# A change to a kernel

A Trainium2 kernel in raw Bass. Each change is traced through the code before it is run; then its result is given, and at the end why.

## The inputs

From the reference program:

~~~python
kernel_name = 'mk_xattn_ffn_d1_seqx_r8_1ece05'
~~~

The reference program's inputs, by name, type and shape:

~~~text
x: float32 [16, 256, 128]
ctx_768: float32 [16, 64, 96]
L0_xattn_Wq: float32 [128, 128]
L0_xattn_bq: float32 [128]
L0_xattn_Wk: float32 [96, 128]
L0_xattn_bk: float32 [128]
L0_xattn_Wv: float32 [96, 128]
L0_xattn_bv: float32 [128]
L0_xattn_Wo: float32 [128, 128]
L0_xattn_bo: float32 [128]
L0_ffn_gate_w: float32 [64, 128]
L0_ffn_gate_bias: float32 [64]
L0_ffn_eg_w: float32 [64, 64, 128]
L0_ffn_eu_w: float32 [64, 64, 128]
L0_ffn_ed_w: float32 [64, 128, 64]
L0_ffn_sg_w: float32 [128, 128]
L0_ffn_su_w: float32 [128, 128]
L0_ffn_sd_w: float32 [128, 128]
~~~

## The kernel

This version passes the check below. Parts that the changes do not touch are left out, as marked.

~~~python
from contextlib import ExitStack
import numpy as np
import concourse.bass as bass
from concourse import mybir
F32 = mybir.dt.float32
BF16 = mybir.dt.bfloat16
I32 = mybir.dt.int32
U32 = mybir.dt.uint32
ALU = mybir.AluOpType
ACT = mybir.ActivationFunctionType
AX = mybir.AxisListType
P = 128
B = 16
TPB = 2
TOK = TPB * P
KV = 64
D = 128
DC = 96
NH = 16
DH = D // NH
HP = NH // 2
VW = 32
PARTS = 3
BIAS_STEPS = 1 + PARTS ** 2
RG = 4
HR = NH // RG
CHUNK = 2 * TOK
E = 64
INTER = 64
G = 8
TOPK = 6
QUAD = 4
SLOTS = 4
YS_SLOTS = 4
U = P // 2
MOST_OPENED = TOK // U
HALVES = P // U
PAGES = (2 * E + B * TOK * TOPK // U) // HALVES
SPLIT = B - 4
SPLIT_UNITS = E + SPLIT * TOK * TOPK // U
NQ = PAGES // QUAD
OLD_PAGES = SPLIT_UNITS // HALVES
NEW_PAGES = PAGES - OLD_PAGES
HELD = E // (HALVES * QUAD)
SPLIT_QUAD = SPLIT_UNITS // HALVES // QUAD
UNIT_TILES = (SPLIT_UNITS - E + P - 1) // P
CODES = HALVES * P // (HALVES * QUAD)
FILL = B * TOK * TOPK // P // B
OLD_FILLS = 1 + OLD_PAGES // FILL
FILLS = OLD_FILLS + 1 + NEW_PAGES // FILL
FIRST_SUM = (E // HALVES + FILL) // QUAD + 4
STORE_BEHIND = SLOTS + 2
FIRST_STORE = FIRST_SUM + 2 * TPB + STORE_BEHIND
GATHERS_A_QUAD = TOPK // 2
FIRST_BEAT = FIRST_SUM - 6
LANDED_AT = FIRST_SUM - 3
MOST_A_QUAD = 4
SHARED_FIRST = 2
CODES_AT = 2
SHARED_AT = FIRST_SUM - 3
SCALE = 1.0 / float(np.sqrt(DH))
EPS = 1e-5
BIG = 3.0e38
TAKEN = -1.0e38
ROUTE_STEPS = 18
PLACE_STEPS = 19
VBUFS = 3
X_PIECES = ((0, 1), (1, 2), (2, 4), (4, 8), (8, 12), (12, 16))
CTX_PIECES = ((0, 1), (1, 2), (2, 6), (6, 16))
UPFRONT = 5
MADE = 9
XN2_SLOTS = 6
A_BATCH = TPB * TOPK
SENT_A_TURN = 10
HELD_BACK = 5
def build(nc, x, ctx_cols, wq, bq, wk, bk, wv, bv, wo, bo, gate_cols, gate_bias, expert_gu, expert_d, shared_gu, shared_d, out, old_pages, new_pages, old_results, new_results):
    with ExitStack() as ctx:
        def sb(name, shape, dt=F32):
            return ctx.enter_context(nc.sbuf_tensor(name, shape, dt))
        def ps(name, cols):
            return ctx.enter_context(nc.psum_tensor(name, [P, cols], F32))
        def sem(name):
            return ctx.enter_context(nc.semaphore(name))
        bank_s = ps("bank_s", RG * CHUNK)
        bank_q = ps("bank_q", 512)
        bank_o = ps("bank_o", 512)
        bank_r = ps("bank_r", 512)
        bank_w = ps("bank_w", 512)
# ... lines 89 to 97 left out
        xb = sb("xb", [P, B * TPB, D])
        ident = sb("ident", [P, P])
        before = sb("before", [P, P])
# ... lines 101 to 111 left out
        wo_s = sb("wo_s", [D, D])
# ... lines 113 to 120 left out
        bias_h = sb("bias_h", [P, TPB * D], BF16)
        row_h = sb("row_h", [P, P], BF16)
# ... lines 123 to 134 left out
        st2 = sb("st2", [P, TPB, 6])
# ... lines 136 to 146 left out
        o_t = sb("o_t", [P, TOK])
# ... lines 148 to 210 left out
        st1_done, mv1_done, st2_done, mv2_done = sem("st1_done"), sem("mv1_done"), sem("st2_done"), sem("mv2_done")
# ... lines 212 to 220 left out
        wo_done, x2_done = sem("wo_done"), sem("x2_done")
# ... lines 222 to 240 left out
        def line(ap):
            return ap.rearrange("(a n) -> a n", a=1)
        def col(ap):
            return ap.rearrange("(p a) -> p a", a=1)
        def pages_before(b):
            return (E if b < SPLIT else 2 * E) // HALVES + FILL * (b + 1)
        def quads_before(b):
            return pages_before(b) // QUAD
        def fills_before(b):
            if b < SPLIT:
                return 1 + (pages_before(b) - OLD_PAGES % FILL + FILL - 1) // FILL
            return OLD_FILLS + 1 + (pages_before(b) - OLD_PAGES - NEW_PAGES % FILL + FILL - 1) // FILL
        def quad_in(both, q):
            new = q >= SPLIT_QUAD
            at = q - SPLIT_QUAD if new else q
            return both[new][at:at + 1, :, :, :]
        def held(q):
            for start in (0, SPLIT_QUAD):
                if start <= q < start + HELD:
                    return HALVES * QUAD * (q - start)
            return None
        def read_before(q):
            return sum(held(i) is None for i in range(q))
        def code_of(q, half):
            n = q - HELD if q < SPLIT_QUAD else UNIT_TILES * (CODES // HALVES) + q - SPLIT_QUAD - HELD
            return codes[0:1, HALVES * n + half:HALVES * n + half + 1]
        def shared_of(q):
            b, odd = divmod(q - SHARED_AT, 2)
            b += SHARED_FIRST
            return (b, odd) if SHARED_FIRST <= b < B else (None, None)
        def on(n):
            return 0 <= n < B
        def norms(b):
            return slice(0 if on(b + 3) else TPB, 2 * TPB if on(b - 2) else TPB)
        def any_norm(b):
            return on(b + 3) or on(b - 2)
        FIRST_BODY, BODIES_END = -3, B + 3
        def filling(b):
            return 1 <= b <= 2
        block = ctx.enter_context(nc.Block())
        @block.sync
        def _(sp):
            def load_x(i):
                part = slice(TPB * X_PIECES[i][0], TPB * X_PIECES[i][1])
                sp.dma_start(xb[:, part, :], x_v[:, part, :]).then_inc(x_in[i], 16)
            def load_ctx(i):
                part = slice(CTX_PIECES[i][0], CTX_PIECES[i][1])
                sp.dma_start(ctx_t[:, part, :], ctx_cols[:, part, :]).then_inc(ctx_in[i], 16)
            def load_experts(w):
                part = slice(4 * w, 4 * w + 4)
                sp.dma_start(w_gu[:, part, :], expert_gu[:, part, :]).then_inc(experts_in, 16)
                sp.dma_start(w_d[0:INTER, part, :], expert_d[:, part, :]).then_inc(experts_in, 16)
                last = w == B - 1
                sp.dma_start(w_d[INTER:2 * INTER, 4 * w:4 * w + 4 - last, :], expert_d[:, 4 * w + 1:4 * w + 5 - last, :]).then_inc(experts_in, 16)
                if last:
                    sp.dma_start(w_d[INTER:2 * INTER, E - 1:E, :], expert_d[:, 0:1, :]).then_inc(experts_in, 16)
            def prefill(k):
                new = k >= OLD_FILLS
                pages, i = (new_pages, k - OLD_FILLS) if new else (old_pages, k)
                first = (NEW_PAGES if new else OLD_PAGES) % FILL
                start = 0 if i == 0 else (first + (i - 1) * FILL) * P
                rows = first if i == 0 else FILL
                if k > 0:
                    sp.wait_ge(prefilled, 16 * k)
                sp.dma_start(pages[start:start + rows * P, :].rearrange("(p r) h -> p (r h)", p=P),
                             empty[:, 0:rows, :].rearrange("p r h -> p (r h)")).then_inc(prefilled, 16)
            load_x(0)
            load_ctx(0)
# ... lines 309 to 330 left out
            def pages_complete(batches):
                for i in range(XN2_SLOTS):
                    sp.wait_ge(scattered[i], 16 * A_BATCH * ((batches - i + XN2_SLOTS - 1) // XN2_SLOTS))
            def store_results(q):
                j = q % SLOTS
                sp.wait_ge(y_ready, q + 1)
                sp.dma_start(quad_in(results_v, q).rearrange("a p g h -> (a p) g h"), y_s[j][:, :, :]).then_inc(y_out[j], 16)
            def store(b):
                sp.wait_ge(summed, TPB * (b + 1))
                sp.dma_start(out_v[:, b * TPB:(b + 1) * TPB, :], xb[:, b * TPB:(b + 1) * TPB, :]).then_inc(out_done, 16)
            stored = 0
            for q in range(NQ):
# ... lines 343 to 361 left out
        def _(pool):
            pool.memset(ident[:, :], 0.0).then_inc(zeroed, 1)
            pool.memset(head_mask[:, :], 1.0).then_inc(zeroed, 1)
            pool.wait_ge(zeroed, 2)
# ... lines 366 to 380 left out
            pool.iota(iota_e[:, :], [[1, E]], base=0, channel_multiplier=0,
                      allow_small_or_imprecise_dtypes=True).then_inc(made, 1)
            pool.iota(base2[:, :], [[U, E]], base=U, channel_multiplier=0,
                      allow_small_or_imprecise_dtypes=True).then_inc(made, 1)
            pool.iota(unit[:, :], [[P, UNIT_TILES]], base=E, channel_multiplier=1,
                      allow_small_or_imprecise_dtypes=True).then_inc(made, 1)
            for i in range(VBUFS):
                pool.memset(v_s[i][:, :, :], 0.0).then_inc(values_zeroed, 1)
            def inverse_deviations(b):
                part = norms(b)
                pool.wait_ge(ve_done, b + 4)
                if b >= FIRST_BODY + 2:
                    if on(b + 3):
                        pool.wait_ge(xn_ready, TPB * (b + 2))
                    if b >= 4:
                        pool.wait_ge(xn2_ready, TPB * (b - 3))
                pool.tensor_tensor(rstd[b % 2][:, part], ve[:, part], minus_half[:, part], ALU.pow).then_inc(rstd_done, 1)
            def scatter(n, t, k):
                if t == 0 and k == 0:
                    pool.wait_ge(place_ready, n + 1)
                    pool.wait_ge(xn2_ready, TPB * (n + 1))
                    pool.wait_ge(prefilled, 16 * fills_before(n))
                pool.indirect_dma_start(out=(new_pages if n >= SPLIT else old_pages)[:, :], out_offset=bass.IndirectOffsetOnAxis(
                    ap=place_i[:, TPB * n + t, k:k + 1], axis=0), in_=xn2[n % XN2_SLOTS][:, t, :],
                    in_offset=None).then_inc(scattered[n % XN2_SLOTS], 16)
            def sent_by(b):
                return max(0, SENT_A_TURN * (b - 2) - HELD_BACK)
            def scatters(first, after):
                for i in range(first, after):
                    n, place = divmod(i, A_BATCH)
                    scatter(n, place // TOPK, place % TOPK)
            def beat(q, part):
                if q >= NQ:
                    return
                if part == 0:
                    pool.wait_ge(act_ready, q + 1)
                elif part == 1:
                    pool.wait_ge(pxt_ready, min(q + 2, NQ))
                elif part == 2:
                    pool.wait_ge(h_ready, HALVES * (q + 1))
                else:
                    pool.wait_ge(y_ready, q)
# ... lines 423 to 450 left out
            def gather_beat(step):
                late, late_part = divmod(step, MOST_A_QUAD)
                q, part = divmod(step, GATHERS_A_QUAD)
                if LANDED_AT + late > FIRST_BEAT + q:
                    beat(LANDED_AT + late, late_part)
                else:
                    beat(FIRST_BEAT + q, (0, 2, 3)[part])
            def gather(n):
                landed = quads_before(n // TPB)
                done = (new_results[0:(landed - SPLIT_QUAD) * QUAD * P, :] if n // TPB >= SPLIT
                        else old_results[0:landed * QUAD * P, :])
                if n % TPB == 0:
                    for j in range(SLOTS):
# ... lines 464 to 466 left out
                for k in range(TOPK):
                    gather_beat(TOPK * n + k)
                    pool.indirect_dma_start(out=ys[n % YS_SLOTS][:, k, :], out_offset=None, in_=done,
                                            in_offset=bass.IndirectOffsetOnAxis(ap=place_i[:, n, k:k + 1], axis=0)
                                            ).then_inc(ys_in[n % YS_SLOTS], 16)
            for n in range(TPB * B):
                gather(n)
        @block.scalar
        def _(act):
            for dst, src in ((wq_s, wq), (wk_s, wk)):
                act.dma_start(dst[:, :], src).then_inc(proj_in, 16)
            for dst, src in ((bq_s, bq), (bk_s, bk)):
                act.dma_start(dst[:, :], col(src)).then_inc(qk_bias_in, 16)
            act.dma_start(wo_s[:, :], wo).then_inc(out_in, 16)
            act.dma_start(bv_s[:, :], col(bv)).then_inc(out_in, 16)
            act.dma_start(bo_s[:, :], line(bo).to_broadcast([P, D])).then_inc(out_in, 16)
            act.dma_start(gb_s[:, :], line(gate_bias).to_broadcast([P, E])).then_inc(gate_in, 16)
            def copy(dst, src):
                return act.activation(dst, src, ACT.Copy)
            def transposed_x(n):
                act.wait_ge(xt_done, n + 1)
                copy(xn_t[:, :], bank_q[:, 0:TOK]).then_inc(xts_ready, 1)
            def evacuate_qk(n):
                act.wait_ge(qkv_done, n + 1)
                act.activation(q_t[n % 2][:, :], bank_q[:, 0:TOK], ACT.Identity, bias=bqs_s[:, 0:1], scale=SCALE).then_inc(q_ready, 1)
                for i in range(HR):
                    act.activation(k_exp[n % 2][:, i * KV:(i + 1) * KV], bank_q[:, TOK:TOK + KV], ACT.Identity,
                                   bias=bkm_s[:, i:i + 1], scale=mask_r[:, i:i + 1]).then_inc(kexp_ready, 1)
            def transposed_x2(n):
                act.wait_ge(x2t_done, n + 1)
                copy(x_all[:, n * TOK:(n + 1) * TOK], bank_r[:, 0:TOK]).then_inc(x2t_ready, 1)
            def exps(b):
                if b > 0:
                    act.wait_ge(pv_done, b)
                for c in range(RG):
                    act.wait_ge(chunk_done, RG * b + c + 1)
                    act.activation(p_t[:, c, :], chunk[c], ACT.Exp).then_inc(p_ready, 1)
            def copy_raw(b):
                act.wait_ge(pv_done, b + 1)
                copy(o_raw[:, :, :].rearrange("p s q -> p (s q)"), bank_o[:, :]).then_inc(raw_ready, 1)
            def transposed_o(b):
                act.wait_ge(ot_done, b + 1)
                copy(o_t[:, :], bank_o[:, 0:TOK]).then_inc(ot_ready, 1)
            def half_tanh(n):
                act.wait_ge(logit_done, n + 1)
                act.activation(sig[:, :, :].rearrange("p t e -> p (t e)"), bank_r[:, TOK:TOK + TPB * E], ACT.Tanh,
                               scale=0.5).then_inc(sig_ready, 1)
            def evacuate_v(n):
                if n >= VBUFS:
                    act.wait_ge(pv_done, n - VBUFS + 1)
                for h in range(2):
                    rows = slice(h * KV, (h + 1) * KV)
                    copy(v_s[n % VBUFS][rows, :, h * (DH + 1):h * (DH + 1) + DH],
                         bank_q[rows, TOK + KV:TOK + KV + D].rearrange("p (a h d) -> p a h d", h=2, d=DH)[
                             :, :, h, :]).then_inc(vblk_ready, 1)
            def normalise(n, tile, dst, side, at, done):
                act.wait_ge(nmr_done, at + 4)
                for t in range(TPB):
                    c = tile + t
                    act.activation(dst[:, t, :], xb[:, TPB * n + t, :], ACT.Identity, bias=nmr[side][:, c:c + 1],
                                   scale=rstd[side][:, c:c + 1]).then_inc(done, 1)
            def normalise_x(n, side):
                normalise(n, 0, xn, side, n - 3, xn_ready)
            def normalise_x2(n, side):
                if n >= XN2_SLOTS:
                    act.wait_ge(scattered[n % XN2_SLOTS], 16 * A_BATCH * (n // XN2_SLOTS))
                normalise(n, TPB, xn2[n % XN2_SLOTS], side, n + 2, xn2_ready)
            def copy_ranks(n):
                act.wait_ge(ranks_done, n + 1)
                act.wait_ge(placed, PLACE_STEPS * n)
                copy(ranks[:, :, :].rearrange("p a e -> p (a e)"), bank_r[:, 0:(TPB + 1) * E]).then_inc(ranks_ready, 1)
            def body(b):
                side = b % 2
                if filling(b):
                    if on(b - 3):
                        copy_ranks(b - 3)
                    if on(b - 2):
                        normalise_x2(b - 2, side)
                    transposed_x(b + 2)
                    if on(b - 2):
                        transposed_x2(b - 2)
                    copy_raw(b - 1)
                    if on(b - 2):
                        half_tanh(b - 2)
                    transposed_o(b - 1)
                    exps(b)
                    evacuate_qk(b + 2)
                else:
                    if on(b + 2):
                        transposed_x(b + 2)
                    if on(b - 1):
                        copy_raw(b - 1)
                    if on(b - 3):
                        copy_ranks(b - 3)
                    if on(b - 2):
                        normalise_x2(b - 2, side)
                    if on(b - 2):
                        transposed_x2(b - 2)
                    if on(b):
                        exps(b)
                    if on(b - 2):
                        half_tanh(b - 2)
                    if on(b + 2):
                        evacuate_qk(b + 2)
                    if on(b - 1):
                        transposed_o(b - 1)
                if on(b + 2):
                    evacuate_v(b + 2)
                if on(b + 3):
                    normalise_x(b + 3, side)
            body(FIRST_BODY)
            act.wait_ge(dve_made, 2)
            act.wait_ge(values_zeroed, VBUFS)
            body(FIRST_BODY + 1)
            for b in range(FIRST_BODY + 2, BODIES_END):
                body(b)
            def page_x(q):
                act.wait_ge(pxt_done, q + 1)
                copy(pxt[q % 2][:, :], xt_ps[q % 2]).then_inc(pxt_ready, 1)
            def page_result(q):
                j = q % SLOTS
                act.wait_ge(y_done, q + 1)
                if q >= SLOTS:
                    act.wait_ge(y_out[j], 16 * (q // SLOTS))
                copy(y_s[j][:, :, :], y_ps[q % 2][:, :].rearrange("p (g h) -> p g h", g=QUAD)).then_inc(y_ready, 1)
            upper_experts = {}
            def fetch_gu_upper(q):
                act.wait_ge(codes_ready, 1)
                v = nc.values_load(code_of(q, 1), engines=(mybir.EngineType.Activation,), min_val=0,
                                   max_val=E ** QUAD - 1,
                                   skip_runtime_bounds_check_because="it packs four results of max_index over E experts")
                upper_experts[q] = [(v // E ** g) % E for g in range(QUAD)]
                if q >= 2:
                    act.wait_ge(gu_done, q - 1)
                for g, e in enumerate(upper_experts[q]):
                    copied = copy(gu_now[q % 2][:, g, 1, :], w_gu[:, bass.ds(e, 1), :].rearrange("p e i -> p (e i)"))
                copied.then_inc(gu_upper, 1)
            def fetch_d_upper(q):
                if q >= 3:
                    act.wait_ge(y_done, q - 2)
                for g, e in enumerate(upper_experts.pop(q)):
                    copied = copy(d_now[q % 3][INTER:2 * INTER, g, :],
                                  w_d[INTER:2 * INTER, bass.ds((e + (E - 1)) % E, 1), :].rearrange("p e h -> p (e h)"))
                copied.then_inc(d_upper, 1)
            def quad(q):
# ... lines 612 to 625 left out
            def shared(b):
                act.wait_ge(sh_in, b + 1)
                if b >= 2:
                    act.wait_ge(sh_ready, b - 1)
                act.activation(sh_act[b % 2][:, :], sh_bank[b % 2][:, 0:TOK], ACT.Silu).then_inc(sh_silu, 1)
# ... lines 631 to 638 left out
        def _(dve):
# ... lines 640 to 647 left out
            for g in range(QUAD):
                if g == 0:
                    dve.tensor_copy(digits[:, :, :], digit_at[:, :, 0, :]).then_inc(digits_made, 1)
                else:
                    dve.wait_ge(digits_made, g)
                    dve.scalar_tensor_tensor(out=digits[:, :, :], in0=digit_at[:, :, g, :], scalar=float(E ** g), in1=digits[:, :, :],
                                             op0=ALU.mult, op1=ALU.add).then_inc(digits_made, 1)
            for j in range(2):
                dve.memset(h_t[j][:, :, :, :], 0.0).then_inc(h_zeroed, 1)
# ... lines 657 to 661 left out
            for u in range(2):
                dve.tensor_reduce(mask_r[:, 2 * u:2 * u + 2], head_mask[:, :].rearrange("p (r u v) -> p u v r", r=RG, u=2)[:, 1 - u, :, :],
                                  AX.X, ALU.add).then_inc(masks_made, 1)
            dve.wait_ge(masks_made, 2)
            for u in range(2):
# ... lines 667 to 671 left out
            def x_tile(i):
                return xb[:, bass.ds(i, 1), :].rearrange("p t h -> p (t h)")
            def stats(n, t, st, st_done):
                dve.bn_stats(st[:, t, :], x_tile(TPB * n + t)).then_inc(st_done, 1)
            def aggregate(st, mv, mv_done):
                for t in range(TPB):
                    dve.bn_aggr(mv[:, t, :], st[:, t, :]).then_inc(mv_done, 1)
            def maxima(b, j):
                dve.tensor_reduce(minus_max[:, j, :].rearrange("p (r u s) -> p r u s", r=RG, u=2)[:, :, :, 0:2],
                                  bank_s[:, :].rearrange("p (r t u v k) -> p r t u v k", r=RG, t=TPB, u=2, k=KV)[:, :, j, :, :, :], AX.X,
                                  ALU.max, negate=True).then_inc(mx_done, 1)
            def routing(n, fillers):
                at = {}
                def chained(name, ins):
                    at[name] = len(at) + 1
                    ins.then_inc(route, 1)
                def after(name):
                    dve.wait_ge(route, n * ROUTE_STEPS + at[name])
                def filler():
                    if fillers:
                        fillers.pop(0)()
# ... lines 693 to 735 left out
            def place_step(n, name, ins):
                places_at.setdefault(name, len(places_at) + 1)
                ins.then_inc(placed, 1)
            def after_place_step(n, name):
                dve.wait_ge(placed, PLACE_STEPS * n + places_at[name])
            nothing = lambda: None
            def find_rows(n, midway):
# ... lines 743 to 748 left out
                if n == SPLIT:
                    dve.memset(fill[:, :], 0.0).then_inc(fresh, 1)
                    dve.tensor_scalar(base2[:, :], iota_e[:, :], 1.0, float(U), ALU.add, ALU.mult).then_inc(fresh, 1)
                    dve.wait_ge(fresh, 2)
                chained("filled_to", dve.tensor_tensor(filled_to[:, :], ranks[:, TPB, :], fill[:, :], ALU.add))
# ... lines 754 to 758 left out
                chained("row_here", dve.scalar_tensor_tensor(out=row[:, :, :], in0=rank[:, :, :], scalar=-float(U),
                                                             in1=both(base2), op0=ALU.add, op1=ALU.add))
                after("full")
                more = full
                for m in range(2, MOST_OPENED + 1):
                    chained(("opens", m), dve.scalar_tensor_tensor(out=opens[:, :], in0=filled_to[:, :], scalar=float(m * U),
                                                                   in1=more[:, :], op0=ALU.is_gt, op1=ALU.add))
                    more = opens
                    after(("opens", m))
                last_page = first_page[:, :] if n in (0, SPLIT) else next_page[:, n - 1, E - 1:E]
                chained("pages", dve.tensor_tensor_scan(next_page[:, n, :], opens[:, :], zeros[:, :], last_page, ALU.add, ALU.add))
                chained("fill", dve.scalar_tensor_tensor(out=fill[:, :], in0=opens[:, :], scalar=-float(U),
                                                         in1=filled_to[:, :], op0=ALU.mult, op1=ALU.add))
                midway()
                after("pages")
# ... lines 774 to 781 left out
                chained("on", dve.scalar_tensor_tensor(out=base2[:, :], in0=opens[:, :], scalar=float(U), in1=base2[:, :],
                                                       op0=ALU.mult, op1=ALU.add))
                after("jump")
                chained("jumped", dve.scalar_tensor_tensor(out=jumped[:, :, :], in0=rank[:, :, :], scalar=float(U),
                                                           in1=both(jump), op0=ALU.is_ge, op1=ALU.mult))
                chained("move", dve.tensor_tensor(move[:, :], jump[:, :], full[:, :], ALU.mult))
                after("jumped")
                chained("row", dve.tensor_tensor(row[:, :, :], row[:, :, :], jumped[:, :, :], ALU.add))
                after("move")
                chained("base2", dve.tensor_tensor(base2[:, :], base2[:, :], move[:, :], ALU.add))
            def pick_rows(n):
                after_place_step(n, "row")
                if n > 0:
                    dve.wait_ge(place_ready, n)
                place_step(n, "pick", dve.tensor_tensor(picked[:, :, :, :], is_expert[:, :, :, :],
                                                        row[:, :, :].unsqueeze(2).to_broadcast([P, TPB, TOPK, E]), ALU.mult))
                assert len(places_at) == PLACE_STEPS
            def places_to_int(n):
                after_place_step(n, "pick")
                with nc.allow_low_precision(reason="one row of at most 2 ** 15 and zeros are exact in float32"):
                    dve.tensor_reduce(place_i[:, TPB * n:TPB * (n + 1), :], picked[:, :, :, :], AX.X, ALU.add).then_inc(place_ready, 1)
            pv = bank_o[:, :].rearrange("p (a e) -> p a e", e=VW)[:, :, 0:2 * (DH + 1)].rearrange("p a (v e) -> p a v e", e=DH + 1)
            def sum_inverse(b):
                dve.wait_ge(back_done, b + 1)
                dve.reciprocal(rsum[:, :].rearrange("p (a v) -> p a v", v=2), pv[:, :, :, DH]).then_inc(rsum_done, 1)
            def divide_by_sum(b):
                dve.wait_ge(rsum_done, b + 1)
                dve.tensor_tensor(o_s[:, :, :].rearrange("p (a v) d -> p a v d", v=2), pv[:, :, :, 0:DH],
                                  rsum[:, :].rearrange("p (a v) -> p a v", v=2).unsqueeze(3).to_broadcast([P, TPB * HP, 2, DH]),
                                  ALU.mult).then_inc(o_ready, 1)
            def add_attention(b):
                dve.wait_ge(wo_done, b + 1)
                xt = xb[:, bass.ds(TPB * b, TPB), :]
                dve.tensor_tensor(xt, bank_o[:, TOK:2 * TOK].rearrange("p (t h) -> p t h", h=D), xt, ALU.add).then_inc(x2_done, 1)
            def residual_stats(n):
                for t in range(TPB):
                    stats(n, t, st2, st2_done)
            def first_stats(n, t):
                for i, (start, after) in enumerate(X_PIECES):
                    if n == start and t == 0:
                        dve.wait_ge(x_in[i], 16)
                if t == 0 and n > 0:
                    dve.wait_ge(mv1_done, TPB * n)
                stats(n, t, st1, st1_done)
            def deviations(b):
                part = norms(b)
                if on(b + 3):
                    dve.wait_ge(mv1_done, TPB * (b + 4))
                if on(b - 2):
                    dve.wait_ge(mv2_done, TPB * (b - 1))
                if b > FIRST_BODY:
                    dve.wait_ge(rstd_done, b + 3)
                dve.tensor_scalar(ve[:, part], mv[:, part, 1], EPS, None, ALU.add).then_inc(ve_done, 1)
            def shifts(b):
                part = norms(b)
                dve.wait_ge(rstd_done, b + 4)
                dve.scalar_tensor_tensor(out=nmr[b % 2][:, part], in0=mv[:, part, 0], scalar=-1.0, in1=rstd[b % 2][:, part],
                                         op0=ALU.mult, op1=ALU.mult).then_inc(nmr_done, 1)
            def both_maxima(b):
                dve.wait_ge(scores_done, b + 1)
                for j in range(TPB):
                    maxima(b, j)
            def less_max(b):
                dve.wait_ge(mxt_done, b + 1)
                for u in range(2):
                    dve.scalar_tensor_tensor(out=q_less[u][:, :], in0=bank_s[:, RG * CHUNK - TOK:], scalar=half_mask[:, u:u + 1],
                                             in1=q_t[b % 2][:, :], op0=ALU.mult, op1=ALU.add).then_inc(less_ready, 1)
            def places_first(b):
                shifts(b)
                if on(b - 3):
                    find_rows(b - 3, nothing)
                    pick_rows(b - 3)
                    places_to_int(b - 3)
                both_maxima(b)
                sum_inverse(b - 1)
                divide_by_sum(b - 1)
                less_max(b)
            def maxima_first(b):
                if on(b):
                    both_maxima(b)
                if any_norm(b):
                    shifts(b)
                less = (lambda: less_max(b)) if on(b) else nothing
                if on(b - 3):
                    find_rows(b - 3, less)
                else:
                    less()
                if on(b - 1):
                    sum_inverse(b - 1)
                if on(b - 3):
                    pick_rows(b - 3)
                if on(b - 1):
                    divide_by_sum(b - 1)
                if on(b - 3):
                    places_to_int(b - 3)
            def body(b):
                if filling(b):
                    places_first(b)
                    fillers = [nothing]
                else:
                    maxima_first(b)
                    fillers = [nothing]
                if on(b + 4):
                    fillers += [nothing, lambda: first_stats(b + 4, 0), nothing, lambda: first_stats(b + 4, 1)]
                if on(b - 2):
                    routing(b - 2, fillers)
                for step in fillers:
                    step()
                if on(b - 1):
                    add_attention(b - 1)
                    dve.wait_ge(x2_done, b)
                    residual_stats(b - 1)
                if any_norm(b):
                    dve.wait_ge(nmr_done, b + 4)
                if on(b - 1):
                    dve.wait_ge(st2_done, TPB * b)
                    aggregate(st2, mv2, mv2_done)
                if on(b + 4):
                    dve.wait_ge(st1_done, TPB * (b + 5))
                    aggregate(st1, mv1, mv1_done)
                if any_norm(b + 1):
                    deviations(b + 1)
            first_stats(0, 0)
            first_stats(0, 1)
            dve.wait_ge(st1_done, TPB)
            aggregate(st1, mv1, mv1_done)
            deviations(FIRST_BODY)
            dve.tensor_copy(before_h[:, :], before[:, :])
            dve.wait_ge(values_zeroed, VBUFS)
            for i in range(VBUFS):
                dve.memset(v_s[i][0:KV, :, DH:DH + 1], 1.0)
                dve.memset(v_s[i][KV:P, :, 2 * DH + 1:2 * DH + 2], 1.0)
# ... lines 914 to 916 left out
            dve.scalar_tensor_tensor(out=bkm_s[:, :], in0=mask_r[:, :], scalar=bk_s[:, 0:1], in1=below[:, :],
                                     op0=ALU.mult, op1=ALU.add).then_inc(dve_made, 1)
            body(FIRST_BODY + 1)
            dve.wait_ge(out_in, 48)
            dve.tensor_scalar(bv_rep[:, :], wo_s[:, :], 0.0, bv_s[:, 0:1], ALU.mult, ALU.add).then_inc(bvrep_ready, 1)
            body(FIRST_BODY + 2)
            dve.wait_ge(bias_done, 1)
            dve.tensor_tensor(bias_s[:, :].rearrange("p (t h) -> p t h", h=D), bank_o[:, 0:TPB * D].rearrange("p (t h) -> p t h", h=D),
                              bo_s[:, :].unsqueeze(1).to_broadcast([P, TPB, D]), ALU.add).then_inc(bias_part, 1)
            dve.wait_ge(bias_part, 1)
            steps = 1
            left = bias_s
            for r in range(PARTS):
                for g in range(r, PARTS):
                    rows = slice(g * VW, (g + 1) * VW)
                    dve.tensor_copy(bias_h[rows, :], left[rows, :]).then_inc(bias_part, 1)
                    steps += 1
                dve.wait_ge(bias_part, steps)
                for g in range(r + 1, PARTS):
                    rows = slice(g * VW, (g + 1) * VW)
                    dve.tensor_tensor(bias_rest[rows, :], left[rows, :], bias_h[rows, :], ALU.subtract).then_inc(bias_part, 1)
                    steps += 1
                dve.wait_ge(bias_part, steps)
                left = bias_rest
            dve.wait_ge(gate_in, 32)
            dve.tensor_scalar(gb_half[:, :], gb_s[:, :], 0.5, None, ALU.add)
            for b in range(FIRST_BODY + 3, BODIES_END):
                body(b)
            def count_units():
                for c in range(UNIT_TILES + 1):
                    batches, tile = (slice(0, SPLIT), c) if c < UNIT_TILES else (slice(SPLIT, B), 0)
                    size = batches.stop - batches.start
                    if c > 0:
# ... lines 950 to 958 left out
                dve.scalar_tensor_tensor(out=unit_expert[:, :], in0=batches_by[:, :], scalar=-float(E), in1=opened_by[:, :],
                                         op0=ALU.mult, op1=ALU.add).then_inc(counted, 1)
            def keep_codes():
                dve.wait_ge(codes_done, 1)
                dve.tensor_copy(codes[:, :], bank_w[0:1, 0:(UNIT_TILES + 1) * CODES]).then_inc(codes_ready, 1)
            lower_experts = {}
            def fetch_gu_lower(q):
                dve.wait_ge(codes_ready, 1)
                v = nc.values_load(code_of(q, 0), engines=(mybir.EngineType.DVE,), min_val=0,
                                   max_val=E ** QUAD - 1,
                                   skip_runtime_bounds_check_because="it packs four results of max_index over E experts")
                lower_experts[q] = [(v // E ** g) % E for g in range(QUAD)]
                if q >= 2:
                    dve.wait_ge(gu_done, q - 1)
                for g, e in enumerate(lower_experts[q]):
                    copied = dve.tensor_copy(gu_now[q % 2][:, g, 0, :], w_gu[:, bass.ds(e, 1), :].rearrange("p e i -> p (e i)"))
                copied.then_inc(gu_lower, 1)
            def fetch_d_lower(q):
                if q >= 3:
                    dve.wait_ge(y_done, q - 2)
                for g, e in enumerate(lower_experts.pop(q)):
                    copied = dve.tensor_copy(d_now[q % 3][0:INTER, g, :],
                                             w_d[0:INTER, bass.ds(e, 1), :].rearrange("p e h -> p (e h)"))
                copied.then_inc(d_lower, 1)
            def combine(n):
                dve.wait_ge(ys_in[n % YS_SLOTS], 16 * TOPK * (n // YS_SLOTS + 1))
                dve.wait_ge(sh_added, n // TPB + 1)
                xt = xb[:, n, :]
                for k in range(TOPK):
                    if k > 0:
                        dve.wait_ge(added, (TOPK - 1) * n + k)
                    part = dve.scalar_tensor_tensor(out=xt, in0=ys[n % YS_SLOTS][:, k, :], scalar=weight[:, n, k:k + 1], in1=xt,
                                                    op0=ALU.mult, op1=ALU.add)
                    part.then_inc(added if k < TOPK - 1 else summed, 1)
            def combine_next(q):
                n, odd = divmod(q - FIRST_SUM, 2)
                if n >= 0 and not odd:
                    combine(n)
# ... lines 997 to 1017 left out
            def shared_product(b):
                dve.wait_ge(sh_silu, b + 1)
                if b >= 2:
                    dve.wait_ge(sh_done, b - 1)
                dve.tensor_tensor(sh_h[b % 2][:, :], sh_bank[b % 2][:, TOK:2 * TOK], sh_act[b % 2][:, :],
                                  ALU.mult).then_inc(sh_ready, 1)
            def shared_sum(b):
                dve.wait_ge(sh_done, b + 1)
                xt = xb[:, bass.ds(TPB * b, TPB), :]
                dve.tensor_tensor(xt, sh_bank[b % 2][:, 0:TOK].rearrange("p (t h) -> p t h", h=D), xt, ALU.add).then_inc(sh_added, 1)
            dve.wait_ge(route, ROUTE_STEPS * B)
            dve.wait_ge(placed, PLACE_STEPS * B)
# ... lines 1030 to 1037 left out
        def _(pe):
            def transposes(outs, ins, done):
                for o, i in zip(outs, ins):
                    k = i.shape[0]
                    last = pe.transpose(o, i, ident[0:k, 0:k])
                last.then_inc(done, 1)
            def mm(dst, w, v):
                return pe.matmul(dst, w, v, start=True, stop=True)
            def transpose_x(n):
                pe.wait_ge(xn_ready, TPB * (n + 1))
                if n > 0:
                    pe.wait_ge(q_ready, n)
                    pe.wait_ge(kexp_ready, HR * n)
                    pe.wait_ge(vblk_ready, 2 * n)
                transposes([bank_q[:, t * P:(t + 1) * P] for t in range(TPB)], [xn[:, t, :] for t in range(TPB)], xt_done)
            def project(n):
                pe.wait_ge(xts_ready, n + 1)
                if n == 0:
                    pe.wait_ge(proj_in, 48)
                for i, (start, after) in enumerate(CTX_PIECES):
                    if n == start:
                        pe.wait_ge(ctx_in[i], 16)
                mm(bank_q[:, 0:TOK], wq_s[:, :], xn_t[:, :])
                mm(bank_q[:, TOK:TOK + KV], wk_s[:, :], ctx_t[:, n, 0:KV])
                mm(bank_q[:, TOK + KV:TOK + KV + D], ctx_t[:, n, :], wv_s[:, :]).then_inc(qkv_done, 1)
            def transpose_x2(n):
                pe.wait_ge(xn2_ready, TPB * (n + 1))
                pe.wait_ge(ranks_ready, n)
                transposes([bank_r[:, t * P:(t + 1) * P] for t in range(TPB)], [xn2[n % XN2_SLOTS][:, t, :] for t in range(TPB)], x2t_done)
            def logits(n):
                pe.wait_ge(x2t_ready, n + 1)
                if n == 0:
                    pe.wait_ge(gate_in, 32)
                for t in range(TPB):
                    last = mm(bank_r[:, TOK + t * E:TOK + (t + 1) * E], x_all[:, n * TOK + t * P:n * TOK + (t + 1) * P], gw_t[:, :])
                last.then_inc(logit_done, 1)
            def count_choosers(n):
                pe.wait_ge(chosen_ready, n + 1)
                mm(bank_r[:, 0:E], before_h[:, :], chosen[:, 0, :])
                pe.matmul(bank_r[:, E:2 * E], before_h[:, :], chosen[:, 1, :], start=True, stop=False)
                pe.matmul(bank_r[:, E:2 * E], ones_h[:, :], chosen[:, 0, :], start=False, stop=True)
                pe.matmul(bank_r[:, 2 * E:3 * E], ones_h[:, :], chosen[:, 0, :], start=True, stop=False)
                pe.matmul(bank_r[:, 2 * E:3 * E], ones_h[:, :], chosen[:, 1, :], start=False, stop=True).then_inc(ranks_done, 1)
            def scores(b):
                pe.wait_ge(q_ready, b + 1)
                pe.wait_ge(kexp_ready, HR * (b + 1))
                if b > 0:
                    pe.wait_ge(p_ready, RG * b)
                for j in range(TPB):
                    for r in range(RG):
                        rows = slice(r * VW, (r + 1) * VW)
                        last = mm(chunk[r][:, j * TOK:(j + 1) * TOK], q_t[b % 2][rows, j * P:(j + 1) * P], k_exp[b % 2][rows, :])
                last.then_inc(scores_done, 1)
            def transpose_max(b):
                pe.wait_ge(mx_done, TPB * (b + 1))
                transposes([bank_s[:, RG * CHUNK - TOK + t * P:RG * CHUNK - TOK + (t + 1) * P] for t in range(TPB)],
                           [minus_max[:, t, :] for t in range(TPB)], mxt_done)
            def products(b, c, u):
                rows = slice(c * VW, (c + 1) * VW)
                return mm(chunk[c][:, u * TOK:(u + 1) * TOK], k_exp[b % 2][rows, u * P:(u + 1) * P], q_less[u][rows, :])
            def shifted_scores(b):
                pe.wait_ge(less_ready, 2 * b + 1)
                for c in range(RG - 1):
                    products(b, c, 0)
                pe.wait_ge(less_ready, 2 * b + 2)
                products(b, RG - 1, 0)
                for c in range(RG):
                    products(b, c, 1).then_inc(chunk_done, 1)
            def values(b):
                pe.wait_ge(p_ready, RG * (b + 1))
                pe.wait_ge(vblk_ready, 2 * (b + 1))
                if b == 0:
                    pe.wait_ge(bias_part, BIAS_STEPS)
                else:
                    pe.wait_ge(x2_done, b)
                for a in range(HP):
                    j, half = a % RG, a // RG
                    last = mm(bank_o[j * VW:(j + 1) * VW, half * TOK:(half + 1) * TOK], v_s[b % VBUFS][:, a, :],
                              p_t[:, a // 2, (1 - a % 2) * TOK:(2 - a % 2) * TOK])
                last.then_inc(pv_done, 1)
            def transpose_back(b):
                pe.wait_ge(raw_ready, b + 1)
                transposes([bank_o[:, i * P:(i + 1) * P] for i in range(2 * TPB)],
                           [o_raw[:, i % 2, (i // 2) * P:(i // 2 + 1) * P] for i in range(2 * TPB)], back_done)
            def transpose_o(b):
                pe.wait_ge(o_ready, b + 1)
                o_flat = o_s[:, :, :].rearrange("p h d -> p (h d)")
                transposes([bank_o[:, t * P:(t + 1) * P] for t in range(TPB)],
                           [o_flat[:, t * P:(t + 1) * P] for t in range(TPB)], ot_done)
            def out_projection(b):
                pe.wait_ge(ot_ready, b + 1)
                rows = slice(0, PARTS * VW)
                pe.matmul(bank_o[:, TOK:TOK + TPB * D], row_h[rows, :], bias_h[rows, :], start=True, stop=False)
                for t in range(TPB):
                    last = pe.matmul(bank_o[:, TOK + t * D:TOK + (t + 1) * D], o_t[:, t * P:(t + 1) * P], wo_s[:, :],
                                     start=False, stop=t == TPB - 1)
                last.then_inc(wo_done, 1)
            def filling_body(b):
                values(b - 1)
                if on(b - 3):
                    count_choosers(b - 3)
                transpose_x(b + 2)
                if on(b - 2):
                    transpose_x2(b - 2)
                    logits(b - 2)
                transpose_back(b - 1)
                transpose_max(b)
                transpose_o(b - 1)
                shifted_scores(b)
                out_projection(b - 1)
                project(b + 2)
                scores(b + 1)
            def body(b):
                if filling(b):
                    filling_body(b)
                    return
                if on(b - 1):
                    values(b - 1)
                if on(b + 2):
                    transpose_x(b + 2)
                if on(b - 3):
                    count_choosers(b - 3)
                if on(b - 1):
                    transpose_back(b - 1)
                if on(b):
                    transpose_max(b)
                if on(b - 2):
                    transpose_x2(b - 2)
                if on(b):
                    shifted_scores(b)
                if on(b - 2):
                    logits(b - 2)
                if on(b + 2):
                    project(b + 2)
                if on(b + 1):
                    scores(b + 1)
                if on(b - 1):
                    transpose_o(b - 1)
                    out_projection(b - 1)
            pe.wait_ge(ident_made, 1)
            body(FIRST_BODY)
            body(FIRST_BODY + 1)
            pe.wait_ge(bvrep_ready, 1)
            for t in range(TPB):
                last = mm(bank_o[:, t * D:(t + 1) * D], bv_rep[:, :], wo_s[:, :])
            last.then_inc(bias_done, 1)
            pe.wait_ge(dve_made, 2)
            for b in range(FIRST_BODY + 2, BODIES_END):
                body(b)
            def page_x(q):
                j = q % SLOTS
                pe.wait_ge(page_in[j], 16 * (q // SLOTS + 1))
                transposes([xt_ps[q % 2][:, g * P:(g + 1) * P] for g in range(QUAD)], [pg[j][:, g, :] for g in range(QUAD)],
                           pxt_done)
            def gate_up(q):
                pe.wait_ge(pxt_ready, q + 1)
                first = held(q)
                if first is None:
                    pe.wait_ge(gu_lower, read_before(q) + 1)
                    pe.wait_ge(gu_upper, read_before(q) + 1)
                for u in range(HALVES * QUAD):
                    g, h = divmod(u, HALVES)
                    gu = gu_now[q % 2][:, g, h, :] if first is None else w_gu[:, first + u, :]
                    last = mm(gu_ps[q % 2][:, u * U:(u + 1) * U], gu, pxt[q % 2][:, u * U:(u + 1) * U])
                last.then_inc(gu_done, 1)
            def down(q):
                pe.wait_ge(h_ready, HALVES * (q + 1))
                first = held(q)
                if first is None:
                    pe.wait_ge(d_lower, read_before(q) + 1)
                    pe.wait_ge(d_upper, read_before(q) + 1)
                if q >= 2:
                    pe.wait_ge(y_ready, q - 1)
                for g in range(QUAD):
                    d = d_now[q % 3][:, g, :] if first is None else w_d[:, first + HALVES * g, :]
                    last = mm(y_ps[q % 2][:, g * D:(g + 1) * D], h_t[q % 2][:, g, :, :].rearrange("p h t -> p (h t)"), d)
                last.then_inc(y_done, 1)
            def shared_gate_up(b):
                cols = slice(b * TOK, (b + 1) * TOK)
                if b >= 2:
                    pe.wait_ge(sh_added, b - 1)
                    pe.wait_ge(codes_ready, 1)
                mm(sh_bank[b % 2][:, 0:TOK], sg_t[:, :], x_all[:, cols])
                mm(sh_bank[b % 2][:, TOK:2 * TOK], su_t[:, :], x_all[:, cols]).then_inc(sh_in, 1)
            def shared_down(b):
                pe.wait_ge(sh_ready, b + 1)
                for t in range(TPB):
                    end = mm(sh_bank[b % 2][:, t * D:(t + 1) * D], sh_h[b % 2][:, t * P:(t + 1) * P], sd_t[:, :])
                end.then_inc(sh_done, 1)
            def pack_codes():
                pe.wait_ge(counted, 2 * (UNIT_TILES + 1) + 1)
                pe.wait_ge(sh_added, SHARED_FIRST)
                pe.wait_ge(digits_made, QUAD)
                for c in range(UNIT_TILES + 1):
                    last = mm(bank_w[0:1, c * CODES:(c + 1) * CODES], unit_expert[:, c:c + 1], digits[:, :, :].rearrange("p q h -> p (q h)"))
                last.then_inc(codes_done, 1)
            pe.wait_ge(p_ready, RG * B)
            pe.wait_ge(x2_done, B)
            pe.wait_ge(ranks_ready, B)
            pe.wait_ge(shared_in, 32)
            pe.wait_ge(vblk_ready, 2 * B)
            for b in range(SHARED_FIRST):
                shared_gate_up(b)
            page_x(0)
            pe.wait_ge(h_zeroed, 2)
            pe.wait_ge(experts_in, 48 * B + 16)
            for q in range(NQ):
                gate_up(q)
                if q + 1 < NQ:
                    page_x(q + 1)
                b, odd = shared_of(q)
                if b is not None and not odd:
                    shared_gate_up(b)
                if b is not None and odd:
                    shared_down(b)
                if q > 0:
                    down(q - 1)
                if q == CODES_AT:
                    pack_codes()
                if q == 0:
# ... lines 1258 to 1260 left out
INPUTS = ["x", "ctx_768", "L0_xattn_Wq", "L0_xattn_bq", "L0_xattn_Wk", "L0_xattn_bk", "L0_xattn_Wv", "L0_xattn_bv",
          "L0_xattn_Wo", "L0_xattn_bo", "L0_ffn_gate_w", "L0_ffn_gate_bias", "L0_ffn_eg_w", "L0_ffn_eu_w",
          "L0_ffn_ed_w", "L0_ffn_sg_w", "L0_ffn_su_w", "L0_ffn_sd_w"]
def kernel(**inputs):
    import concourse.bacc as bacc
    from concourse.bass_utils import run_bass_kernel_spmd
    nc = bacc.Bacc("TRN2", target_bir_lowering=False, num_devices=1)
    w = {name.replace("L0_xattn_", "").replace("L0_ffn_", ""): np.asarray(inputs[name]) for name in INPUTS}
    ctx_cols = w["ctx_768"].transpose(2, 0, 1)
# ... lines 1270 to 1277 left out
    for name, a in layouts.items():
        a = np.ascontiguousarray(a)
        arrays[f"in_{name}"] = a
        args.append(nc.dram_tensor(f"in_{name}", a.shape, mybir.dt.from_np(a.dtype), kind="ExternalInput").ap())
    args.append(nc.dram_tensor("out_x", (B, TOK, D), F32, kind="ExternalOutput").ap())
    args += [nc.dram_tensor(f"{age}_{what}", (n * P, D), F32, kind="Internal").ap()
# ... lines 1284 to 1287 left out
~~~

## The check

Each version is built for the chip and then run in the instruction-level simulator with its race detector on. The run must end, and the outputs must be finite and agree with the reference within bounds. A version can fail by a data race, a semaphore race, a deadlock, NaN or inf, wrong values, a read of memory that it has not written, or a refusal by the build. The simulator fills memory that was never written with NaN and refuses most reads of bytes that still belong to an earlier tile.

## Change 1, to the kernel above

~~~diff
--- before.py
+++ after.py
@@ -507,6 +507,9 @@
             def transposed_o(b):
                 act.wait_ge(ot_done, b + 1)
                 copy(o_t[:, :], bank_o[:, 0:TOK]).then_inc(ot_ready, 1)
+            def keep_x2(b):
+                act.wait_ge(wo_done, b + 1)
+                copy(xb[:, TPB * b:TPB * (b + 1), :], bank_w[:, 0:TPB * D].rearrange("p (t h) -> p t h", h=D)).then_inc(x2_done, 1)
             def half_tanh(n):
                 act.wait_ge(logit_done, n + 1)
                 act.activation(sig[:, :, :].rearrange("p t e -> p (t e)"), bank_r[:, TOK:TOK + TPB * E], ACT.Tanh,
@@ -530,6 +533,7 @@
             def normalise_x2(n, side):
                 if n >= XN2_SLOTS:
                     act.wait_ge(scattered[n % XN2_SLOTS], 16 * A_BATCH * (n // XN2_SLOTS))
+                act.wait_ge(x2_done, n + 1)
                 normalise(n, TPB, xn2[n % XN2_SLOTS], side, n + 2, xn2_ready)
             def copy_ranks(n):
                 act.wait_ge(ranks_done, n + 1)
@@ -572,6 +576,8 @@
                         transposed_o(b - 1)
                 if on(b + 2):
                     evacuate_v(b + 2)
+                if on(b - 1):
+                    keep_x2(b - 1)
                 if on(b + 3):
                     normalise_x(b + 3, side)
             body(FIRST_BODY)
@@ -809,13 +815,10 @@
                 dve.tensor_tensor(o_s[:, :, :].rearrange("p (a v) d -> p a v d", v=2), pv[:, :, :, 0:DH],
                                   rsum[:, :].rearrange("p (a v) -> p a v", v=2).unsqueeze(3).to_broadcast([P, TPB * HP, 2, DH]),
                                   ALU.mult).then_inc(o_ready, 1)
-            def add_attention(b):
-                dve.wait_ge(wo_done, b + 1)
-                xt = xb[:, bass.ds(TPB * b, TPB), :]
-                dve.tensor_tensor(xt, bank_o[:, TOK:2 * TOK].rearrange("p (t h) -> p t h", h=D), xt, ALU.add).then_inc(x2_done, 1)
             def residual_stats(n):
+                dve.wait_ge(wo_done, n + 1)
                 for t in range(TPB):
-                    stats(n, t, st2, st2_done)
+                    dve.bn_stats(st2[:, t, :], bank_w[:, t * D:(t + 1) * D]).then_inc(st2_done, 1)
             def first_stats(n, t):
                 for i, (start, after) in enumerate(X_PIECES):
                     if n == start and t == 0:
@@ -888,8 +891,6 @@
                 for step in fillers:
                     step()
                 if on(b - 1):
-                    add_attention(b - 1)
-                    dve.wait_ge(x2_done, b)
                     residual_stats(b - 1)
                 if any_norm(b):
                     dve.wait_ge(nmr_done, b + 4)
@@ -1108,8 +1109,6 @@
                 pe.wait_ge(vblk_ready, 2 * (b + 1))
                 if b == 0:
                     pe.wait_ge(bias_part, BIAS_STEPS)
-                else:
-                    pe.wait_ge(x2_done, b)
                 for a in range(HP):
                     j, half = a % RG, a // RG
                     last = mm(bank_o[j * VW:(j + 1) * VW, half * TOK:(half + 1) * TOK], v_s[b % VBUFS][:, a, :],
@@ -1124,12 +1123,18 @@
                 o_flat = o_s[:, :, :].rearrange("p h d -> p (h d)")
                 transposes([bank_o[:, t * P:(t + 1) * P] for t in range(TPB)],
                            [o_flat[:, t * P:(t + 1) * P] for t in range(TPB)], ot_done)
+            def residual(b):
+                rows = slice(0, PARTS * VW)
+                if b > 0:
+                    pe.wait_ge(x2_done, b)
+                    pe.wait_ge(st2_done, TPB * b)
+                pe.matmul(bank_w[:, 0:TPB * D], row_h[rows, :], bias_h[rows, :], start=True, stop=False)
+                for t in range(TPB):
+                    pe.matmul(bank_w[:, t * D:(t + 1) * D], ident[:, :], xb[:, TPB * b + t, :], start=False, stop=False)
             def out_projection(b):
                 pe.wait_ge(ot_ready, b + 1)
-                rows = slice(0, PARTS * VW)
-                pe.matmul(bank_o[:, TOK:TOK + TPB * D], row_h[rows, :], bias_h[rows, :], start=True, stop=False)
                 for t in range(TPB):
-                    last = pe.matmul(bank_o[:, TOK + t * D:TOK + (t + 1) * D], o_t[:, t * P:(t + 1) * P], wo_s[:, :],
+                    last = pe.matmul(bank_w[:, t * D:(t + 1) * D], o_t[:, t * P:(t + 1) * P], wo_s[:, :],
                                      start=False, stop=t == TPB - 1)
                 last.then_inc(wo_done, 1)
             def filling_body(b):
@@ -1142,6 +1147,7 @@
                     logits(b - 2)
                 transpose_back(b - 1)
                 transpose_max(b)
+                residual(b - 1)
                 transpose_o(b - 1)
                 shifted_scores(b)
                 out_projection(b - 1)
@@ -1172,6 +1178,7 @@
                 if on(b + 1):
                     scores(b + 1)
                 if on(b - 1):
+                    residual(b - 1)
                     transpose_o(b - 1)
                     out_projection(b - 1)
             pe.wait_ge(ident_made, 1)
@@ -1233,6 +1240,7 @@
                 last.then_inc(codes_done, 1)
             pe.wait_ge(p_ready, RG * B)
             pe.wait_ge(x2_done, B)
+            pe.wait_ge(st2_done, TPB * B)
             pe.wait_ge(ranks_ready, B)
             pe.wait_ge(shared_in, 32)
             pe.wait_ge(vblk_ready, 2 * B)
~~~

### Trace

1. The hunks in order.
- ACT `keep_x2(b)`, new: waits `wo_done >= b+1`, copies PSUM `bank_w[:, 0:256]` to `xb[:, 2b:2b+2, :]`, increments `x2_done`.
- ACT `normalise_x2`: adds a wait `x2_done >= n+1`.
- ACT `body`: calls `keep_x2(b-1)` after `evacuate_v(b+2)`.
- DVE `add_attention` removed, with its wait on `wo_done`, its read of `bank_o[:, 256:512]` and its `x2_done` increment. `residual_stats` now waits `wo_done >= n+1` and reads `bank_w[:, t*128:(t+1)*128]`.
- DVE `body`: drops the `add_attention` call and `dve.wait_ge(x2_done, b)`.
- PE `values`: drops `pe.wait_ge(x2_done, b)`.
- PE `residual(b)`, new: waits `x2_done >= b` and `st2_done >= 2b`, then a bias matmul and two identity matmuls of `xb` into `bank_w`. `out_projection` accumulates into `bank_w` instead of `bank_o`.
- PE `filling_body` and `body`: call `residual(b-1)` before `transpose_o(b-1)`.
- PE tail: adds a wait `st2_done >= 32`.

2. Size of `bank_w`. `ps("bank_w", 512)` holds 512 fp32 per partition, 2 KiB, one bank. `bank_s` has 4*512 = 2048 columns, four banks, and with four single banks the total is eight. No space is added. Both new readers use columns 0:256 on all 128 partitions, so all four quadrants.

3. Do the two readers of `bank_w` overlap? PE ends `out_projection(0)` with `last.then_inc(wo_done, 1)`, giving `wo_done` = 1. In ACT `body(1)`, `keep_x2(0)` runs `act.wait_ge(wo_done, 1)` and copies `bank_w[:, 0:256]`. In DVE `body(1)`, `residual_stats(0)` runs `dve.wait_ge(wo_done, 1)` and then `bn_stats` on `bank_w[:, 0:128]` and `bank_w[:, 128:256]`. The same increment releases both engines.

4. Does anything order the DVE read after the ACT read? That would take a DVE wait on `x2_done >= 1`, or on a later ACT increment. The line `dve.wait_ge(x2_done, b)` is removed. The printed DVE waits earlier in `body(1)` are:
- `rstd_done`, from Pool.
- `scores_done`, `back_done` and `mxt_done`, from PE instructions that precede `out_projection(0)`.
- `rsum_done`, `mv1_done` and `x_in`.

Those PE instructions wait on ACT's `raw_ready` and earlier, and `copy_raw(0)` precedes `keep_x2(0)` on ACT. For b = 1, `on(-1)` is false, so `routing` does not run, and `on(-2)` is false, so `find_rows` does not run. The left-out lines of those two functions therefore play no part in this trip. DVE's read is not ordered after ACT's.

5. Does anything order the ACT read after the DVE read? That would take an ACT wait on `st2_done >= 2` or on something later from DVE. ACT `body(1)` waits on `xt_done`, `pv_done`, `ot_done`, `chunk_done`, `qkv_done` and `wo_done`, all from PE. `qkv_done >= 4` comes from `project(3)`, which waits on `xts_ready` and `ctx_in` only. PE first waits on `st2_done >= 2` in `residual(1)`, in PE `filling_body(2)`, and that function also waits on `x2_done >= 1`, so it lies after `keep_x2(0)`. ACT's next DVE-fed wait, `nmr_done >= 5` in `normalise_x(4)`, comes after `keep_x2(0)` and is met by `shifts(1)`, which precedes the stats. No line orders the two reads either way.

6. Are two reads a fault? The Trainium skill, "PSUM — Partial Sum Buffer", states that two engines on one bank and quadrant at once raise `PSUM_COLLISION`, a ScalarE read against a VectorE read included, whether or not the columns coincide. It adds that colliding readers mostly get wrong data. This is a bank conflict on `bank_w`, first for batch 0.

7. Middle and last trips. In b = 8, `keep_x2(7)` and `residual_stats(7)` both wait `wo_done >= 8`. PE order there is `project(10)`, `scores(9)`, `residual(7)`, `transpose_o(7)`, `out_projection(7)`. ACT does `transposed_o(7)`, `evacuate_v(10)`, then blocks on `wo_done`, while DVE blocks on the same value after `routing(6)`. Both may start on the same increment. `routing(6)` concerns batch 6 and cannot wait on `wo_done`'s successor in the printed lines. For b = 16, both wait `wo_done >= 16`, and the pair recurs.

8. PE writes against those readers. `residual(1)` waits `x2_done >= 1` and `st2_done >= 2`, so both readers of batch 0 are complete before the `start=True` matmul. `residual(15)` waits 15 and 30. After the loop `x2_done >= 16` and the new `st2_done >= 32` precede later uses such as `pack_codes`. The definitions of `sh_bank`, `xt_ps`, `gu_ps` and `y_ps` are left out; their printed uses lie after that tail.

9. Accumulation flags. The bias matmul with `start=True` writes all 128 partitions, columns 0:256, clears the bank's bits and sets those columns. The identity matmuls and the projection matmuls use `start=False` and add. In `filling_body` the matmuls in between go to `bank_o` and to `chunk`, which the `maxima` view places in `bank_s`, so the bits survive. The sum is bias + x + o·Wo, as before. `ident` and `xb` are both F32 in SBUF, and N = 128 fits a bank. `bias_h` is ready by `bias_part >= BIAS_STEPS` in `values(0)`, before `residual(0)`.

10. The removed wait in `values`. The old reader of `bank_o[:, 256:512]` is gone. What remains before `values(b)` writes `bank_o` is ACT's `transposed_o(b-1)` read and DVE's `divide_by_sum(b-1)` read. PE waited `ot_ready >= b` in `out_projection(b-1)` and `o_ready >= b` in `transpose_o(b-1)`, both earlier on its queue, which closes this.

11. `xb` tiles of batch n.
- PE's read in `residual(n)` follows `transpose_x(n)`, whose `xn_ready` wait follows the load.
- ACT's write in `keep_x2(n)` follows `wo_done >= n+1`. The Trainium skill, "TensorE: Matmul & The Clock Gate", states that matmuls complete in program order, so the identity matmuls have finished.
- ACT's own earlier read in `normalise_x(n)` is complete through `xn_ready` → PE → `wo_done`; DVE's `first_stats(n)` precedes that through `nmr_done`.
- ACT's later read in `normalise_x2(n)` is closed by the new `act.wait_ge(x2_done, n + 1)`.
- DVE `shared_sum` waits `sh_done`, which follows PE's tail wait `x2_done >= 16`.

12. `st2` reuse. `aggregate(st2, ...)` of batch n−1 precedes `residual_stats(n)`, with `deviations(n+1)` waiting `mv2_done >= 2n` in between, at the end of `body(n)`. That wait remains.

13. Cycles. `keep_x2(0)` needs `out_projection(0)`, which needs `ot_ready >= 1`, issued earlier in ACT `body(1)`. `residual(1)` in PE body 2 needs ACT and DVE work of body 1, which needs nothing of PE after body 1. `normalise_x(4)` sits behind `keep_x2(0)` and feeds `transpose_x(4)` in PE body 2, after `out_projection(0)`. No cycle forms. `x2_done` has one incrementing engine, 16 increments in order.

14. Weighing. Values, flags, counts and the write-after-read orders close. One fault stands: `keep_x2` on ACT and `residual_stats` on DVE read the single bank `bank_w` with only the shared `wo_done` wait, on all 16 batches, and the lack of ordering holds on every schedule. The remaining doubt is whether the detector reports a read against a read. The forecast is a PSUM bank conflict, first met at batch 0.

Verdict before the run: it fails with a data race (chance of passing: 17 in 100).

### Result

The version failed with a data race.

~~~text
PsumBankConflict: PSUM bank conflict (core 0): Activation READ(bank_w) and the earlier DVE READ(bank_w) both use PSUM bank 7, partitions 0-31, and nothing orders them: the earlier instruction is DVE instruction #89 and engine Activation is only synchronized with DVE instructions through #85.
Prior Instruction I-8249 : DVE BNStats out=[dt.float32@st2_set+6:[[12, 128], [1, 6]]] in=[dt.float32@bank_w_set+128:[[512, 128], [1, 128]]]  update:S[st2_done]++1
Current Instruction I-2274 : ACT Activation wait:S[wo_done]>=1 out=[dt.float32@xb_set:[[4096, 128], [1, 256]]] in=[dt.float32@bank_w_set:[[512, 128], [1, 256]], 0, 1, 0] func=ActivationFunctionType.Copy  update:S[x2_done]++1
~~~

## Trying a fix

Step 3 of the trace found this fault and steps 4 to 6 weighed it: Activation instruction I-2274 is keep_x2(0), I-8249 is the batch 0 BNStats at column 128, and both read bank 7, bank_w. Activation knows DVE only through #85, before #89. As long as both read `bank_w`, a repair must order the two readers.

~~~diff
--- before.py
+++ after.py
@@ -818,4 +818,5 @@
             def residual_stats(n):
                 dve.wait_ge(wo_done, n + 1)
+                dve.wait_ge(x2_done, n + 1)
                 for t in range(TPB):
                     dve.bn_stats(st2[:, t, :], bank_w[:, t * D:(t + 1) * D]).then_inc(st2_done, 1)
~~~

keep_x2(n) raises x2_done to n + 1 when its read completes, so both BNStats of batch n now follow it, on all 16 batches. In the printed lines keep_x2(n) needs only DVE work placed before residual_stats(n), so no cycle should form. PE still waits for both readers before the next overwrite. Remaining risks are a left-out use of bank_w and the changed order of the fp32 sum, which could move a close expert choice; both look small. Chance of passing: 85 in 100.

The patched version passed the check.

The run confirms that the order closes the bank conflict and that no second fault showed in the simulator (the patched version was not run on a chip). It is a cure: on every batch both `bn_stats` reads now follow the copy. It fixes one order of the two reads, the copy first; the bank does not allow them to overlap, and the opposite order would also have kept them apart. The kept `wo_done` wait in `residual_stats` is now implied by the `x2_done` wait. No other printed place needs the same mend.

## Why change 1 failed

The deciding rule is in the message and in the Trainium skill, "PSUM — Partial Sum Buffer": two engines may not use one bank and quadrant at once, read against read included. Before the change DVE's `add_attention` was the one reader of the projection in PSUM, and the statistics came from `xb`. On a chip the fault would bite whenever the reads overlap (not run): that page reports status 1004 and mostly wrong data.

The trace in hindsight. Steps 3 to 6 decided it and hold. Steps 4 and 5 each list one wait that this trip does not make: `x_in`, since `first_stats(5, t)` starts no piece of `X_PIECES`, and `ctx_in`, since `project(3)` starts no piece of `CTX_PIECES`; neither wait is on the other reader, so the conclusion stands. The result settles the doubt of step 14: the detector does report a read against a read. Step 7 spoke only for the printed lines of `routing(6)`, and step 8 left the definitions of `sh_bank`, `xt_ps`, `gu_ps` and `y_ps` unseen; the finding rested on neither. Step 9 took `chunk` to lie in `bank_s` from the `maxima` view, its definition not being printed. The trace named no second fault, and the patched version passed with none showing.

To carry over. When a change lets two engines use the same quadrant of one PSUM bank, reads included, check that one use is ordered after the other's completion, by a direct wait or through a chain of waits; a shared wait on the producing matmul orders neither read against the other.
